# A change to a kernel

A Trainium2 kernel in raw Bass. Each change is traced through the code before it is run; then its result is given, and at the end why.

## The inputs

From the reference program:

~~~python
kernel_name = 'mk_metaformer_d2_conv_nchw256_r2_cfa984'
~~~

The reference program's inputs, by name, type and shape:

~~~text
x: float32 [8, 128, 64, 64]
L0_conv_w1: float32 [32, 128]
L0_conv_b1: float32 [32]
L0_conv_wd: float32 [32, 1, 3, 3]
L0_conv_bd: float32 [32]
L0_conv_w2: float32 [72, 32]
L0_conv_b2: float32 [72]
L0_ffn_W_gat: float32 [128, 16]
L0_ffn_att_src: float32 [4, 4]
L0_ffn_att_dst: float32 [4, 4]
L0_ffn_b_gat: float32 [16]
L0_ffn_ln_gamma: float32 [16]
L0_ffn_ln_beta: float32 [16]
L0_ffn_W1: float32 [4, 128, 256]
L0_ffn_b1: float32 [4, 256]
L0_ffn_W2: float32 [4, 256, 128]
L0_ffn_b2: float32 [4, 128]
L0_ffn_edge_index: int32 [2, 524288]
L1_conv_ln_w: float32 [128]
L1_conv_ln_b: float32 [128]
L1_conv_skip_scale: float32 [1]
L1_conv_proj_w: float32 [128, 128]
L1_conv_proj_b: float32 [128]
L1_conv_W_in: float32 [16, 132]
L1_conv_conv_w: float32 [96, 1, 3]
L1_conv_conv_b: float32 [96]
L1_conv_dt_bias: float32 [4]
L1_conv_A_log: float32 [4]
L1_conv_D: float32 [4]
L1_conv_rms_w: float32 [32]
L1_conv_W_out: float32 [32, 16]
L1_ffn_W_gat: float32 [128, 16]
L1_ffn_att_src: float32 [4, 4]
L1_ffn_att_dst: float32 [4, 4]
L1_ffn_b_gat: float32 [16]
L1_ffn_ln_gamma: float32 [16]
L1_ffn_ln_beta: float32 [16]
L1_ffn_W1: float32 [4, 128, 256]
L1_ffn_b1: float32 [4, 256]
L1_ffn_W2: float32 [4, 256, 128]
L1_ffn_b2: float32 [4, 128]
L1_ffn_edge_index: int32 [2, 524288]
~~~

## The kernel

This version passes the check below. Parts that the changes do not touch are left out, as marked.

~~~python
import numpy as np
import concourse.bass as bass
from concourse import mybir
from contextlib import ExitStack
f32=mybir.dt.float32
u32=mybir.dt.uint32
i32=mybir.dt.int32
bf16=mybir.dt.bfloat16
ALU=mybir.AluOpType
ACT=mybir.ActivationFunctionType
AX=mybir.AxisListType
P=128
# ... lines 13 to 23 left out
    def start(self, eng): eng.sem_inc(self.sem, LEAD)
    def of(self, eng, i): eng.wait_ge(self.sem, i+LEAD+1)
    def before(self, eng, i, buffers): eng.wait_ge(self.sem, i+LEAD+1-buffers)
class Room:
# ... lines 28 to 30 left out
    def sb(self,n,s,d=f32):
        return self.ctx.enter_context(self.nc.sbuf_tensor(f"{self.tag}_{n}",s,d))
    def pb(self,n,s,d=f32):
        return self.ctx.enter_context(self.nc.psum_tensor(f"{self.tag}_{n}",s,d))
    def sem(self,n): return self.nc.alloc_semaphore(f"{self.tag}_{n}")
    def flags(self,names): return [Flag(self.sem(n)) for n in names.split()]
# ... lines 37 to 39 left out
class Stores:
    def __init__(self, room, name):
        self.sems=room.pair(name)
        self.done,=room.flags(name+"_done")
    def start(self, eng): self.done.start(eng)
# ... lines 45 to 51 left out
    def of(self, k, par): return self.sems[par][k%2]
# ... lines 53 to 71 left out
class Norm:
    def __init__(self, nc, room, name, mean_w, eps, source, arrived, dest, dest_free):
# ... lines 74 to 79 left out
        self.logged,=room.flags(name+"_logged")
        self.mean=room.pb(name+"_mean",[P,T])
        self.var=room.pb(name+"_var",[P,T])
        self.averaged,self.centred,self.squared,self.spread,self.scaled,self.normed=room.flags(
            " ".join(name+"_"+s for s in ("averaged","centred","squared","spread","scaled","normed")))
    def pe_start(self,pe):
        self.averaged.start(pe)
        self.spread.start(pe)
# ... lines 88 to 90 left out
    def act_start(self,act):
        self.squared.start(act)
        self.scaled.start(act)
# ... lines 94 to 98 left out
    def pe_var(self,pe,i,par):
        self.squared.of(pe,i)
        self.logged.before(pe,i,1)
        self.nc.tensor.matmul(self.var[:,:],self.mean_w,self.sq[:,par,:],start=True,stop=True).then_inc(self.spread.sem,1)
    def dve_centre(self,dve,i,par):
# ... lines 104 to 106 left out
        self.nc.vector.tensor_tensor(self.cen[:,par,:],self.source(i,par),self.mean[:,:],ALU.subtract).then_inc(self.centred.sem,1)
    def act_square(self,act,i,par):
        self.centred.of(act,i)
        self.spread.before(act,i,2)
        self.nc.scalar.activation(self.sq[:,par,:],self.cen[:,par,:],ACT.Square).then_inc(self.squared.sem,1)
    def act_root(self,act,i,par):
        self.spread.of(act,i)
# ... lines 114 to 116 left out
        self.nc.scalar.activation(self.rstd[:,par,:],self.log[:,par,:],ACT.Exp,scale=-0.5).then_inc(self.scaled.sem,1)
    def dve_scale(self,dve,i,par):
        self.scaled.of(dve,i)
        self.dest_free(dve,i,par)
        self.nc.vector.tensor_tensor(self.dest(i,par),self.cen[:,par,:],self.rstd[:,par,:],ALU.mult).then_inc(self.normed.sem,1)
def lagged(eng, n, stages, base=0, last_first=False, order=None):
# ... lines 123 to 125 left out
    def step(k, par):
        for j,stage in order:
            if isinstance(k,int) and not 0<=k-j<n: continue
            i=k-j if isinstance(base,int) and base==0 else base+(k-j)
# ... lines 130 to 136 left out
COLS=E//P
HI=256
# ... lines 139 to 143 left out
BLK=64
# ... lines 145 to 163 left out
    return tile.rearrange("p ("+" ".join(names)+") -> p "+" ".join(names),**sizes)[tuple(index)]
class Keep:
    def __init__(self, room):
        self.blkf=room.sb("blkf",[P,HI])
        self.blki=room.sb("blki",[P,HI],u32)
        self.ends=room.sb("ends",[P,2])
        self.first=room.sb("first",[P,1],u32)
        self.hasf=room.sb("hasf",[P,HI])
        self.last_row=room.sb("last_row",[P,HI],u32)
        self.start_row=room.sb("start_row",[P,HI],u32)
class Ordering:
    NS=COLS//BLK
    MERGES=range(BITS+1,BITS+LOGP+1)
    PRE=sum(4*k for k in range(1,BITS))+2*BITS
    def __init__(self, nc, r, edges, src_dram, dst_dram, keep):
        self.nc,self.edges,self.src_dram,self.dst_dram,self.keep=nc,edges,src_dram,dst_dram,keep
        self.ei=r.sb("ei",[P,2,COLS],i32)
        self.keys=[r.sb(f"keys{k}",[P,COLS]) for k in range(2)]
        self.pid_i=r.sb("pid_i",[P,P],i32)
        self.ident=r.sb("ident",[P,P])
        self.tri=r.sb("tri",[P,P])
        self.iota_i=r.sb("iota_i",[P,HI],i32)
        self.iota=r.sb("iota",[P,HI],bf16)
        self.odd_i=r.sb("odd_i",[P,1],i32)
        self.sign=r.sb("sign",[P,1])
        self.samp=r.sb("samp",[P,self.NS],i32)
        self.slo=r.sb("slo",[P,self.NS])
        self.shi=r.sb("shi",[P,self.NS])
        self.part=r.sb("part",[P,self.NS],i32)
        self.ohi=r.sb("ohi",[P,2,P],bf16)
        self.olo=r.sb("olo",[P,2,HI],bf16)
        self.zf=r.sb("zf",[P,HI])
# ... lines 196 to 203 stand in the diff
        self.hots,self.counted,self.side,self.step=r.sem("hots"),r.sem("counted"),r.sem("side"),r.sem("step")
    @staticmethod
    def half(tile,h): return tile[:,h*HALFC:(h+1)*HALFC]
    @staticmethod
    def merge_ops(k):
        return (4*(k-BITS), 16, 2, 28 if k<BITS+LOGP else 14)
    def ops_before(self,k): return self.PRE+sum(sum(self.merge_ops(m)) for m in range(BITS+1,k))
    def sync(self,sp):
        sp.dma_start(self.ei[:,:,:],self.edges.rearrange("a (p c) -> p a c",p=P)).then_inc(self.ei_in,16)
    def pool(self,pool):
        pool.iota(self.pid_i[:,:],pattern=[[1,P]],base=0,channel_multiplier=-1).then_inc(self.iotas,1)
        pool.iota(self.odd_i[:,:],pattern=[[0,1]],base=0,channel_multiplier=1).then_inc(self.iotas,1)
        pool.iota(self.iota_i[:,:],pattern=[[1,HI]],base=0,channel_multiplier=0).then_inc(self.iotas,1)
    def vector(self,dve):
        nc,V,keys,ei,made,cmpd,half,merge_ops=self.nc,self.nc.vector,self.keys,self.ei,self.made,self.cmpd,self.half,self.merge_ops
        laid,step,keep,counted=self.laid,self.step,self.keep,self.counted
        dve.wait_ge(self.iotas,3)
        V.tensor_scalar(self.ident[:,:],self.pid_i[:,:],0,None,ALU.is_equal)
        V.tensor_scalar(self.tri[:,:],self.pid_i[:,:],0,None,ALU.is_gt)
        V.tensor_copy(self.iota[:,:],self.iota_i[:,:])
        V.memset(self.zf[:,:],0.0)
        V.tensor_single_scalar(self.odd_i[:,:],self.odd_i[:,:],1,ALU.bitwise_and).then_inc(made,1)
        dve.wait_ge(made,1)
        V.tensor_scalar(self.sign[:,:],self.odd_i[:,:],-2.0,1.0,ALU.mult,ALU.add).then_inc(made,1)
        dve.wait_ge(self.ei_in,16)
        V.tensor_scalar(ei[:,1,:],ei[:,1,:],float(HI),None,ALU.add).then_inc(made,1)
        dve.wait_ge(made,3)
        V.tensor_single_scalar(ei[:,1,:],ei[:,1,:],15,ALU.logical_shift_left).then_inc(made,1)
        dve.wait_ge(made,4)
        V.tensor_tensor(ei[:,0,:],ei[:,0,:],ei[:,1,:],ALU.bitwise_or).then_inc(made,1)
        dve.wait_ge(made,5)
# ... lines 235 to 238 left out
        def order(a,b,low,high,falls=False,into=None):
            low_to,high_to=into or (low(b),high(b))
            V.tensor_tensor(low_to,low(a),high(a),ALU.max if falls else ALU.min).then_inc(cmpd,1)
            V.tensor_tensor(high_to,low(a),high(a),ALU.min if falls else ALU.max).then_inc(cmpd,1)
# ... lines 243 to 292 left out
                    at=cur[0]
                    for s,m in enumerate(range(6,-1,-1)):
                        dve.wait_ge(cmpd,n[0] if s else joined)
                        a,b=half(keys[at],h),half(keys[1-at],h)
                        order(a,b,lambda t: part_of(t,{m:0},BITS-1),lambda t: part_of(t,{m:1},BITS-1))
                        at=1-at
                cur[0]=at
        SORTED=self.ops_before(BITS+LOGP+1)
        assert n[0]==SORTED and cur[0]==self.final()
        done=keys[cur[0]]
        other=keys[1-cur[0]]
        dve.wait_ge(cmpd,SORTED)
        k_=[0]
        def do(ins):
            k_[0]+=1
            ins.then_inc(step,1)
            dve.wait_ge(step,k_[0])
        do(V.tensor_single_scalar(other[:,:].bitcast(i32),done[:,:].bitcast(i32),15,ALU.logical_shift_right))
        V.tensor_single_scalar(ei[:,0,:],done[:,:].bitcast(i32),32767,ALU.bitwise_and).then_inc(self.lists,1)
        do(V.tensor_scalar(self.samp[:,:],other[:,:].bitcast(i32).rearrange("p (b w) -> p b w",w=BLK)[:,:,BLK-1],-float(HI),None,ALU.add))
        dve.wait_ge(self.lists,1)
        do(V.tensor_scalar(done[:,:],other[:,:].bitcast(i32),-float(HI),None,ALU.add))
        dve.sem_inc(self.lists,1)
        V.tensor_copy(keep.ends[:,0:1],done[:,0:1])
        V.tensor_copy(keep.ends[:,1:2],done[:,COLS-1:COLS])
        V.tensor_copy(keep.first[:,:],done[:,0:1])
        do(V.tensor_single_scalar(self.part[:,:],self.samp[:,:],8,ALU.logical_shift_right))
        do(V.tensor_copy(self.shi[:,:],self.part[:,:]))
        do(V.tensor_single_scalar(self.part[:,:],self.samp[:,:],HI-1,ALU.bitwise_and))
        do(V.tensor_copy(self.slo[:,:],self.part[:,:]))
        for c in range(self.NS):
            if c>=2: dve.wait_ge(counted,c-1)
# ... lines 325 to 335 stand in the diff
        cur=(sum(range(1,BITS))+BITS)%2
        for k in self.MERGES: cur=(cur+1+k-BITS+1+4+1+7)%2
        return cur
    def tensor(self,pe):
        nc,keys,cmpd,laid,half=self.nc,self.keys,self.cmpd,self.laid,self.half
        pe.wait_ge(self.ready,1)
        cur=(sum(range(1,BITS))+BITS)%2
        units=0
        def turn_half(h,at,after):
            nonlocal units
            pe.wait_ge(cmpd,after)
            for u in range(HALFC//(UNIT*P)):
                if units>=BANKS: pe.wait_ge(laid,units-BANKS+1)
                for b in range(UNIT):
                    c=h*HALFC+(u*UNIT+b)*P
                    last=nc.tensor.transpose(self.turn[:,units%BANKS,b,:],keys[at][:,c:c+P],self.ident[:,:])
                last.then_inc(self.turned,1)
                units+=1
        for k in self.MERGES:
            turned_ops,upper,meet,lower=self.merge_ops(k)
            before=self.ops_before(k)
            if k==BITS+1: turn_half(0,cur,before), turn_half(1,cur,before)
            else: turn_half(0,cur,before-14), turn_half(1,cur,before)
            cur=(cur+1+k-BITS)%2
            turn_half(0,cur,before+turned_ops//2)
            turn_half(1,cur,before+turned_ops)
# ... lines 362 to 370 stand in the diff
        cur=(sum(range(1,BITS))+BITS)%2
        units=0
        def lay(h,at,flip=None):
            nonlocal units
            for u in range(HALFC//(UNIT*P)):
                act.wait_ge(self.turned,units+1)
                got_=turn[:,units%BANKS,:,:].rearrange("p b c -> p (b c)")
                to=keys[at][:,h*HALFC+u*UNIT*P:h*HALFC+(u+1)*UNIT*P]
                if flip is None:
                    last=nc.scalar.copy(to,got_)
                else:
                    for (o,w,period,sg) in flip:
                        if w==period:
                            pick=lambda t: t
                        else:
                            pick=lambda t: t.rearrange("p (g x) -> p g x",x=period)[:,:,o:o+w]
                        last=nc.scalar.activation(pick(to),pick(got_),ACT.Copy,scale=sg)
                last.then_inc(self.laid,1)
                units+=1
        for k in self.MERGES:
            q=1<<(k-BITS-1)
            if k<BITS+LOGP: flip=[(0,q,4*q,1.0),(q,2*q,4*q,-1.0),(3*q,q,4*q,1.0)]
            else: flip=[(0,q,2*q,1.0),(q,q,2*q,-1.0)]
            for h in range(2): lay(h,1-cur,flip)
            cur=(cur+1+k-BITS)%2
            for h in range(2): lay(h,1-cur)
            cur=(cur+1+4+1+7)%2
        act.wait_ge(self.lists,1)
        nc.scalar.dma_start(self.src_dram,self.ei[:,0,:]).then_inc(self.lists_out,16)
        act.wait_ge(self.lists,2)
        nc.scalar.dma_start(self.dst_dram.rearrange("(p b) w -> p (b w)",p=P),self.keys[self.final()][:,:]).then_inc(self.lists_out,16)
    def stored(self,eng): eng.wait_ge(self.lists_out,32)
def sort_edges(nc, edges, src_dram, dst_dram, keep, clear, tag):
    with ExitStack() as ctx:
        ctx.enter_context(nc.cleanup_on_exit())
        r=Room(nc,ctx,tag)
        o=Ordering(nc,r,edges,src_dram,dst_dram,keep)
# ... lines 408 to 430 left out
class Bounds:
    FETCH=4
    TURNS=HI//4
    def __init__(self, nc, r, dst_dram, keep):
        self.nc,self.dst_dram,self.keep=nc,dst_dram,keep
# ... lines 436 to 446 left out
        self.sideP=r.pb("edge",[P,1])
# ... lines 448 to 450 left out
    def pool(self,pool):
        pool.iota(self.pid_i[:,:],pattern=[[1,P]],base=0,channel_multiplier=-1).then_inc(self.iotas,1)
        pool.iota(self.node_i[:,:],pattern=[[1,HI]],base=0,channel_multiplier=HI).then_inc(self.iotas,1)
        for i in range(self.TURNS):
# ... lines 455 to 458 left out
            for k in range(self.FETCH):
                c=i*self.FETCH+k
                pool.indirect_dma_start(self.got[:,par,k,:],None,self.dst_dram,bass.IndirectOffsetOnAxis(ap=self.keep.blki[:,c:c+1],axis=0)).then_inc(self.fetched[par],16)
    def vector_start(self,dve):
        V=self.nc.vector
        dve.wait_ge(self.iotas,2)
        V.tensor_scalar(self.shift[:,:],self.pid_i[:,:],1,None,ALU.is_equal)
# ... lines 466 to 468 left out
    def turn(self,dve,i,par):
        V=self.nc.vector
        dve.wait_ge(self.fetched[par],(i-par)*8*self.FETCH+16*self.FETCH)
        V.tensor_tensor(self.le[:,par,:,:],self.got[:,par,:,:],self.node[:,bass.ds(i*self.FETCH,self.FETCH)].unsqueeze(2).broadcast_to([P,self.FETCH,BLK]),ALU.is_le).then_inc(self.compared,1)
        dve.wait_ge(self.compared,i+1)
        V.tensor_reduce(self.within[:,bass.ds(i*self.FETCH,self.FETCH)],self.le[:,par,:,:],AX.X,ALU.add)
    def vector_end(self,dve):
        V,keep=self.nc.vector,self.keep
        n=[0]
        def do(ins):
            n[0]+=1
            ins.then_inc(self.tail,1)
            dve.wait_ge(self.tail,n[0])
        do(V.memset(self.start[:,:],0.0))
        do(V.scalar_tensor_tensor(self.end[:,:],keep.blkf[:,:],float(BLK),self.within[:,:],ALU.mult,ALU.add))
# ... lines 484 to 486 left out
        do(V.tensor_copy(self.start[:,0:1],self.sideP[:,:]))
        do(V.tensor_tensor(keep.hasf[:,:],self.end[:,:],self.start[:,:],ALU.is_gt))
        do(V.tensor_scalar(keep.last_row[:,:],self.end[:,:],-1.0,0.0,ALU.add,ALU.max))
        do(V.tensor_scalar(self.tmp[:,:],keep.hasf[:,:],-1.0,-1.0,ALU.mult,ALU.subtract))
        do(V.tensor_tensor(self.tmp[:,:],self.tmp[:,:],self.spare[:,:],ALU.mult))
        do(V.tensor_tensor(self.start[:,:],self.start[:,:],keep.hasf[:,:],ALU.mult))
        do(V.tensor_tensor(keep.start_row[:,:],self.tmp[:,:],self.start[:,:],ALU.add))
    def tensor_end(self,pe):
        pe.wait_ge(self.ended,1)
        self.nc.tensor.matmul(self.sideP[:,:],self.shift[:,:],self.end[:,HI-1:HI],start=True,stop=True).then_inc(self.moved,1)
# ... lines 497 to 499 left out
def involution(nc, x, w1, b1, wd, w2, bd, b2, pick, ones, x_out, beside, tag="c"):
    with ExitStack() as ctx:
# ... lines 502 to 520 left out
        yP=r.pb("yP",[96,T])
        kP=r.pb("kP",[GK,T])
        eP=[r.pb(f"eP{k}",[P,T]) for k in range(3)]
# ... lines 524 to 528 left out
        squeezed,padded,kernels,biased,added=r.flags("squeezed padded kernels biased added")
        spreadk=r.sem("spread_k")
        times=r.sem("times")
        summed=r.sem("summed")
# ... lines 533 to 543 left out
        def _(sp):
# ... lines 545 to 551 left out
            def stores(b,ip):
                def store(j,par):
                    i=b*TPI+j
                    sp.wait_ge(summed,i*9+9)
# ... lines 556 to 583 left out
        def _(pe):
# ... lines 585 to 591 left out
            def image(b,ip):
# ... lines 593 to 605 left out
                def spread(i,j,par,ip):
# ... lines 607 to 610 left out
                tiles(pe,b,ip,kernel_of,spread)
# ... lines 612 to 636 left out
        def _(dve):
# ... lines 638 to 652 left out
            def image(b,ip):
# ... lines 654 to 656 left out
                def weigh(i,j,par,ip):
                    out.done.before(dve,i,2)
                    def multiply(k):
                        kh,kw=k//3,k%3
                        dve.wait_ge(spreadk,i*9+k+1)
                        if k>=3: dve.wait_ge(summed,i*9+k-2)
                        nc.vector.tensor_tensor(prod[:,k%3,:].rearrange("p (a b) -> p a b",b=W),eP[k%3][:,:].rearrange("p (a b) -> p a b",b=W),xn[ip][:,bass.ds(j*ROWS+kh,ROWS),kw:kw+W],ALU.mult).then_inc(times,1)
                    def add(k):
                        before=img[ip][:,bass.ds(j*T,T)] if k==0 else acc[:,par,:]
                        dve.wait_ge(times,i*9+k+4)
                        if k: dve.wait_ge(summed,i*9+k)
                        nc.vector.tensor_tensor(acc[:,par,:],before,prod[:,k%3,:],ALU.add).then_inc(summed,1)
# ... lines 669 to 673 left out
                    dve.wait_ge(summed,i*9+9)
                    nc.vector.sem_inc(added.sem,1)
                    bounds.turn(dve,i,par)
# ... lines 677 to 682 left out
def heads(nc, x, wg, att, ones, xn_out, table, tag="h"):
    with ExitStack() as ctx:
# ... lines 685 to 692 left out
        hp=[r.pb(f"hp{k}",[P,4,HW]) for k in range(2)]
# ... lines 694 to 698 left out
        rows,copied=r.flags("rows copied")
# ... lines 700 to 741 left out
        def _(act):
# ... lines 743 to 746 left out
            def body(i,par):
                rows.of(act,i)
                t_stores.done.before(act,i,2)
                nc.scalar.copy(hs[:,par,:,:],hp[par][:,:,:]).then_inc(copied.sem,1)
# ... lines 751 to 764 left out
COLS=E//P
HI=256
HW=24
GHALF=16
C=128
NF=20
FAR=1e30
SEND=32
GROUP=64
class Gather:
# ... lines 775 to 792 left out
                self.store(sp,t,par)
                self.load(sp,t*2+par+2,par)
        for par in range(2): self.store(sp,COLS//(2*GHALF)-1,par)
        for par in range(2): sp.wait_ge(self.stored[par],8*COLS//GHALF)
    def tile_stored(self,eng,i):
        for s in self.stored: eng.wait_ge(s,(i+1)*(8*C//GHALF))
    def fetch(self,pool,i,par,first):
        pool.wait_ge(self.ring_in[par],(i-par)*8+16)
        pool.sem_inc(self.gate,1)
        if not first:
            pool.wait_ge(self.stored[par],(i-par)*8)
            pool.sem_inc(self.gate,1)
        for k in range(GHALF):
            pool.indirect_dma_start(self.got[:,par,k,:],None,self.table,bass.IndirectOffsetOnAxis(ap=self.ring[:,par,k:k+1].bitcast(u32),axis=0)).then_inc(self.gathered.of(k,par),16)
    def pool(self,pool):
        self.fetch(pool,0,0,True)
        self.fetch(pool,1,1,True)
        with pool.Fori(1,COLS//(2*GHALF)) as t:
            for par in range(2): self.fetch(pool,t*2+par,par,False)
def attention(nc, keep, src, dst, ad, table, rows_d, state_d, bgat, gamma, beta, eye, gates, beside=None, tag="g"):
    with ExitStack() as ctx0:
        ctx0.enter_context(nc.cleanup_on_exit())
        r0=Room(nc,ctx0,tag)
        nodes=r0.sb("nodes",[P,HI,HW])
        ident=r0.sb("eye",[P,P])
        tail=r0.sb("tail",[P,HW])
        with ExitStack() as ctx:
            ctx.enter_context(nc.cleanup_on_exit())
            r=Room(nc,ctx,tag+"1")
            order=beside(Room(nc,ctx,tag+"s")) if beside else None
            g=Gather(nc,r,src,table,rows_d)
            rowfirst=r.sb("rowfirst",[P,HW])
# ... lines 825 to 837 stand in the diff
            send_gate=r.sem("send_gate")
            first_in=r.sem("first_in")
            d_in=r.pair("d_in")
            e_in=r.pair("e_in")
# ... lines 842 to 848 stand in the diff
            str_=state_d.rearrange("(p c) f -> p c f",p=P)
            block=ctx.enter_context(nc.Block())
            @block.sync
            def _(sp):
                sp.dma_start(nodes[:,:,:],table.rearrange("(p n) f -> p n f",p=P)).then_inc(n_in,16)
                sp.dma_start(ident[:,:],eye).then_inc(n_in,16)
                if order: order.sync(sp)
                g.sync(sp)
            @block.gpsimd
            def _(pool):
                if order: order.pool(pool)
                pool.wait_ge(n_in,32)
                pool.sem_inc(send_gate,1)
                for i in range(HI//SEND):
                    par=i%2
                    if i>=2:
                        pool.wait_ge(sent[par],(i-par)//2*SEND*16)
                        pool.sem_inc(send_gate,1)
                    for k in range(i*SEND,(i+1)*SEND):
                        pool.indirect_dma_start(ad,bass.IndirectOffsetOnAxis(ap=keep.start_row[:,k:k+1],axis=0),nodes[:,k,20:24],None).then_inc(sent[par],16)
                pool.indirect_dma_start(rowfirst[:,:],None,table,bass.IndirectOffsetOnAxis(ap=keep.first[:,:],axis=0)).then_inc(first_in,16)
                g.pool(pool)
# ... lines 871 to 877 stand in the diff
                        nc.scalar.dma_start(ds[:,0,1:C+1],dstc[:,0:C]).then_inc(d_in[0],16)
                    else:
                        spread.before(act,i,2)
                        nc.scalar.dma_start(ds[:,par,:],dstc[:,bass.ds(i*C-1,C+1)]).then_inc(d_in[par],16)
# ... lines 882 to 890 stand in the diff
                for s in out_in: act.wait_ge(s,N//2*16)
                if order: order.stored(act)
            @block.vector
            def _(dve):
                if order: order.vector(dve)
                V=nc.vector
                for f in (same,broken,known,shaped,leaky,topped,fallen,shifted,spread,summed): f.start(dve)
                def tile(i,par):
                    begin=isinstance(i,int) and i==0
# ... lines 900 to 940 stand in the diff
                V.tensor_copy(tail[:,:],out[:,1,C,:])
            if order: block.tensor(order.tensor)
        with ExitStack() as ctx:
            ctx.enter_context(nc.cleanup_on_exit())
            r=Room(nc,ctx,tag+"2")
            NR=25
            tot=r.sb("tot",[P,HI,HW])
            meta=r.sb("meta",[P,3,HW])
            tops=r.sb("tops",[P,NF])
            joins=r.sb("joins",[NF,4,P])
            row=r.sb("row",[NF,10,P])
            flag=r.sb("flag",[1,P])
            bring=r.sb("bring",[P,NR])
            node_i=r.sb("node_i",[P,3],i32)
            node=r.sb("node",[P,2])
            count_i=r.sb("count_i",[P,HI],i32)
            count=r.sb("count",[P,HI])
            to_row=r.sb("to_row",[P,P])
            to_col=r.sb("to_col",[P,HI])
            moving=r.sb("moving",[P,2,2,HI])
            carried=r.sb("carried",[P,HI,NF])
            ctop=r.sb("ctop",[P,HI,4])
            cflag=r.sb("cflag",[P,HI])
            self4=r.sb("self4",[P,HI,4])
            top=r.sb("top",[P,HI,4])
            hasbrk=r.sb("hasbrk",[P,HI])
            par3=r.sb("par",[P,3,16])
            eps=r.sb("eps",[P,1])
            m1=r.sb("m1",[P,GROUP,4])
            mt=r.sb("mt",[P,GROUP,4])
            x3=r.sb("x3",[P,3,GROUP,4])
            big=r.sb("big",[P,GROUP,16])
# ... lines 973 to 981 left out
            rowsP=r.pb("rowsP",[NF,4,P])
            topsP=r.pb("topsP",[NF,P])
            colP=r.pb("colP",[P,2,32])
            movedP=[r.pb(f"movedP{k}",[P,2,HI]) for k in range(2)]
# ... lines 986 to 1010 left out
            def _(pool):
                pool.iota(count_i[:,:],pattern=[[1,HI]],base=0,channel_multiplier=0).then_inc(counting,1)
                for i in range(HI//GROUP):
# ... lines 1014 to 1016 left out
                    for k in range(i*GROUP,(i+1)*GROUP):
                        pool.indirect_dma_start(tot[:,k,:],None,state_d,bass.IndirectOffsetOnAxis(ap=keep.last_row[:,k:k+1],axis=0)).then_inc(fetched[i],16)
# ... lines 1019 to 1034 left out
            def _(act):
                nc.scalar.preload_act_table_set("natural_log_exp_and_others")
                turn=[0]
                def go(o,i,f,**kw):
                    turn[0]+=1
                    act.wait_ge(a_go,turn[0])
                    nc.scalar.activation(o,i,f,**kw).then_inc(a_done,1)
                go(row[:,5:7,:],row[:,5:7,:],ACT.Exp)
                for q in range(HI//GROUP):
                    go(x3[:,:,:,:],x3[:,:,:,:],ACT.Exp)
                    go(one[:,:],one[:,:],ACT.Ln,bias=eps[:,0:1])
                    go(one[:,:],one[:,:],ACT.Exp,scale=-0.5)
                    go(ex[:,:,:],ex[:,:,:],ACT.Exp)
            @block.vector
            def _(dve):
# ... lines 1050 to 1052 left out
                def do(ins):
                    n[0]+=1
                    ins.then_inc(step,1)
                    dve.wait_ge(step,n[0])
# ... lines 1057 to 1061 left out
                do(V.tensor_copy(meta[:,0,:],keep.ends[:,0:1].broadcast_to([P,HW])))
                do(V.tensor_copy(meta[:,1,:],keep.ends[:,1:2].broadcast_to([P,HW])))
                do(V.tensor_tensor(meta[:,2,:],meta[:,0,:],meta[:,1,:],ALU.is_equal))
                do(V.tensor_copy(tops[:,0:16].rearrange("p (h e) -> p h e",e=4),tail[:,20:24].unsqueeze(2).broadcast_to([P,4,4])))
# ... lines 1066 to 1071 left out
                do(V.tensor_tensor(joins[:,0,1:P],rowsP[:,0,1:P],joins[:,2,0:P-1],ALU.is_equal))
# ... lines 1073 to 1075 left out
                do(V.tensor_scalar(row[:,0,:],joins[:,0,:],-1.0,FAR,ALU.add,ALU.mult))
                do(V.tensor_scalar(row[:,1,:],joins[:,1,:],-1.0,FAR,ALU.add,ALU.mult))
# ... lines 1078 to 1080 left out
                do(V.tensor_tensor_scan(row[:,4,:],row[:,1,:],row[:,2,:],-FAR,ALU.add,ALU.max))
                do(V.memset(row[:,7,0:1],-FAR))
                do(V.tensor_copy(row[:,7,1:P],row[:,4,0:P-1]))
                do(V.tensor_tensor(row[:,7,:],row[:,7,:],row[:,1,:],ALU.add))
                do(V.tensor_tensor(row[:,5,:],row[:,7,:],row[:,4,:],ALU.subtract))
                do(V.tensor_tensor(row[:,6,:],row[:,2,:],row[:,4,:],ALU.subtract))
# ... lines 1087 to 1094 left out
                do(V.tensor_copy(node_i[:,0:1],keep.ends[:,0:1]))
# ... lines 1096 to 1098 left out
                do(V.tensor_scalar(to_row[:,:],count[:,0:P],node[:,0:1],None,ALU.is_equal))
                do(V.tensor_scalar(to_col[:,:],count[:,:],node[:,1:2],None,ALU.is_equal))
# ... lines 1101 to 1105 left out
                def send(k):
                    if k>=2: dve.wait_ge(moved,k-1)
                    for f in range(2*k,min(2*k+2,NR)):
                        ins=V.tensor_scalar(moving[:,k%2,f%2,:],to_col[:,:],bring[:,f:f+1],None,ALU.mult)
                    ins.then_inc(put,1)
                def take(k):
                    dve.wait_ge(moved,k+1)
                    if k<10: ins=V.tensor_copy(carried[:,:,2*k:2*k+2],movedP[k%2][:,:,:].rearrange("p f n -> p n f"))
                    elif k<12: ins=V.tensor_copy(ctop[:,:,2*k-20:2*k-18],movedP[k%2][:,:,:].rearrange("p f n -> p n f"))
                    else: ins=V.tensor_copy(cflag[:,:],movedP[k%2][:,0,:])
                    ins.then_inc(used,1)
# ... lines 1117 to 1122 left out
                bc=lambda a,w: a.unsqueeze(2).broadcast_to([P,HI,w])
                do(V.tensor_scalar(cflag[:,:],cflag[:,:],-1.0,FAR,ALU.add,ALU.mult))
# ... lines 1125 to 1128 left out
                do(V.tensor_scalar(hasbrk[:,:],keep.hasf[:,:],-1.0,FAR,ALU.add,ALU.mult))
# ... lines 1130 to 1132 left out
                b4=lambda a: a.unsqueeze(3).broadcast_to([P,G,4,4])
                bg=lambda a,w: a.unsqueeze(2).broadcast_to([P,G,w])
                par=lambda k: par3[:,k,:].unsqueeze(1).broadcast_to([P,G,16])
                def group(q):
# ... lines 1137 to 1140 left out
                    V.tensor_tensor(x3[:,0,:,:],m1[:,:,:],mt[:,:,:],ALU.subtract)
                    V.tensor_tensor(x3[:,1,:,:],ctop[:,s,:],mt[:,:,:],ALU.subtract)
                    do(V.tensor_tensor(x3[:,2,:,:],self4[:,s,:],mt[:,:,:],ALU.subtract))
# ... lines 1144 to 1159 left out
                    do(V.tensor_tensor(big[:,:,:],big[:,:,:],bg(one[:,:],16),ALU.subtract))
# ... lines 1161 to 1185 left out
                    do(V.tensor_tensor(ex[:,:,:],sc[:,:,:],cmp[:,:].unsqueeze(1).broadcast_to([P,4,G]),ALU.subtract))
# ... lines 1187 to 1190 left out
                    do(V.tensor_tensor(gt[:,:,s],ex[:,:,:],cmp[:,:].unsqueeze(1).broadcast_to([P,4,G]),ALU.mult))
# ... lines 1192 to 1195 left out
def experts(nc, x, xn, gates, w1, b1, w2, b2, x_out, beside=None, tag="f"):
    with ExitStack() as ctx:
# ... lines 1198 to 1209 left out
        hP=[r.pb(f"hP{k}",[P,2,T]) for k in range(2)]
        oP=[r.pb(f"oP{k}",[P,T]) for k in range(2)]
# ... lines 1212 to 1216 left out
        up,active,down,gated,summed=r.flags("up active down gated summed")
# ... lines 1218 to 1226 left out
        def _(sp):
# ... lines 1228 to 1233 left out
            def store(i,par):
                summed.of(sp,i*EX+EX-1)
# ... lines 1236 to 1290 left out
        def _(dve):
            gated.start(dve)
            summed.start(dve)
            if bounds: bounds.vector_start(dve)
            dve.wait_ge(w_in,64)
            def tile(i,par,more):
# ... lines 1297 to 1299 left out
                for e in range(EX):
# ... lines 1301 to 1304 left out
                    if e: summed.of(dve,u-1)
                    nc.vector.tensor_tensor(acc[:,par,:],xt[:,par,:] if e==0 else acc[:,par,:],part[:,e%2,:],ALU.add).then_inc(summed.sem,1)
                if bounds: bounds.turn(dve,i,par)
# ... lines 1308 to 1312 left out
def mamba_in(nc, x, lnw, lnb, wdt, dtb, ones, xs_out, dt_out, tag="m1"):
    with ExitStack() as ctx:
# ... lines 1315 to 1330 left out
        dP=r.pb("dP",[NDT,T])
# ... lines 1332 to 1337 left out
        affine,stepped,lined,sized,decayed,logged,softened=r.flags("affine stepped lined sized decayed logged softened")
# ... lines 1339 to 1368 left out
        def _(act):
# ... lines 1370 to 1375 left out
            def softplus(i,par):
# ... lines 1377 to 1382 left out
                nc.scalar.activation(soft[:,par,:],mag[:,par,:],ACT.Exp,scale=-1.0).then_inc(decayed.sem,1)
# ... lines 1384 to 1387 left out
        def _(dve):
# ... lines 1389 to 1396 left out
            def scale(i,par):
# ... lines 1398 to 1404 left out
            lagged(dve,TILES,[lambda i,p:n1.dve_centre(dve,i,p),lambda i,p:n1.dve_scale(dve,i,p),lambda i,p:n2.dve_centre(dve,i,p),scale,soften],order=[3,1,2,0,4])
# ... lines 1406 to 1421 left out
K=32
# ... lines 1423 to 1427 left out
def mamba_core(nc, xs, dt, wx, wb, wc, wz, cw, cb, alog_row, alog_col, dcol, consts, y_out, tag="m2"):
    with ExitStack() as ctx:
# ... lines 1430 to 1438 left out
        ds=r.sb("ds",[P,1])
        tri=r.sb("tri",[P,K])
        after=r.sb("after",[P,P])
        same=r.sb("same",[P,P])
# ... lines 1443 to 1445 left out
        keep=r.sb("keep",[P,T])
# ... lines 1447 to 1451 left out
        X,Bc,Cc,Z=[r.sb(n,[P,2,T]) for n in ("X","B","C","Z")]
# ... lines 1453 to 1476 left out
        pj=[r.pb(f"pj{k}",[P,T]) for k in range(2)]
        sg=[r.pb(f"sg{k}",[P,T]) for k in range(2)]
        GP=r.pb("G",[P,T])
        SPs=r.pb("S",[P,T])
        YP=r.pb("Y",[P,T])
        YO=r.pb("YO",[P,T])
# ... lines 1483 to 1492 left out
        stored,=r.flags("stored")
        pT,pA,pX,pB,pC,pZ,segs,gs,ss,cds,ys,yos=r.flags("pT pA pX pB pC pZ segs gs ss cds ys yos")
        stepped,hX,hB,hC,hZ,exs,cde,eas,scop,xbs,pbs=r.flags("stepped hX hB hC hZ exs cde eas scop xbs pbs")
        dtt,dat,rs,scn,sX,sB,sC,sZ,xtt,btt,xd,gm,dec,ms,d0,tm,pb0,s1,sts,car,yy1,yy2,yy3=r.flags("dtt dat rs scn sX sB sC sZ xtt btt xd gm dec ms d0 tm pb0 s1 sts car yy1 yy2 yy3")
        block=ctx.enter_context(nc.Block())
        V,A,TE=nc.vector,nc.scalar,nc.tensor
        def images(eng, stages, begin=None):
            with eng.Fori(0,B) as b:
                if begin: begin(b)
                lagged(eng,UNITS,stages,base=b*UNITS,last_first=True)
        @block.sync
        def _(sp):
            small=((cws[:,:,:],cw.partition_broadcast(P)),(wzs[:,:,:],wz),(hb[:,:],cb),(arow[:,:],alog_row.partition_broadcast(P)),(acol[:,:],alog_col),(ds[:,:],dcol))
            for d,s in small: sp.dma_start(d,s).then_inc(w_in,16)
            for d,n in ((tri[:,:],"tri"),(after[:,:],"after"),(same[:,:],"same"),(blk[:,:],"block"),(place[:,:,:],"place"),(expand[:,:,:],"expand"),(keep[:,:],"keep"),(perm[:,:],"perm")):
# ... lines 1508 to 1545 left out
        def _(pe):
            for f in (pT,pA,pX,pB,pC,pZ,segs,gs,ss,cds,ys,yos): f.start(pe)
# ... lines 1548 to 1563 left out
            def middle(i,q):
                dat.of(pe,i)
                yy1.before(pe,i,1)
                TE.matmul(YO[:,0:CH*H],same[:,:],dAT[:,q,:],start=True,stop=True).then_inc(cds.sem,1)
# ... lines 1568 to 1580 left out
                last.then_inc(gs.sem,1)
# ... lines 1582 to 1610 left out
        def _(act):
# ... lines 1612 to 1614 left out
            A.activation(arow[:,:],arow[:,:],ACT.Exp)
            A.activation(acol[:,:],acol[:,:],ACT.Exp).then_inc(aexp,1)
            act.wait_ge(w_ready,1)
            def halves(i,q):
                pA.of(act,i)
                scn.before(act,i,2)
                A.activation(dA[:,q,:],pj[1][:,:],ACT.Copy,scale=acol[:,0:1]).then_inc(stepped.sem,1)
                for k,(p,bank,flag,used) in enumerate(((pX,0,hX,sX),(pB,1,hB,sB),(pC,0,hC,sC),(pZ,1,hZ,sZ))):
# ... lines 1623 to 1625 left out
                    A.activation(half[:,k,:],pj[bank][:,:],ACT.Identity,scale=0.5,**kw)
                    A.activation(tan[:,k,:],pj[bank][:,:],ACT.Tanh,scale=0.5,**kw).then_inc(flag.sem,1)
            def middle(i,q):
# ... lines 1629 to 1631 left out
                A.activation(cd[:,:],YO[:,0:CH*H],ACT.Exp).then_inc(cde.sem,1)
                ms.before(act,i,1)
                dec.before(act,i,1)
                for c in range(4):
                    segs.of(act,i*4+c)
                    A.activation(EX[:,c*16:c*16+16,:],sg[c%2][:,:].rearrange("p (a l) -> p a l",l=K),ACT.Exp).then_inc(exs.sem,1)
                scn.of(act,i)
                yy1.before(act,i,2)
                A.activation(EA[:,q,:],ac[:,q,:],ACT.Exp).then_inc(eas.sem,1)
                xd.of(act,i)
                ys.before(act,i,2)
                for s in range(SP):
                    last=A.activation(XB[:,q,:,s,:],xdt[:,q,:].rearrange("p (a d) -> p a d",d=HD),ACT.Copy,scale=blk[:,s:s+1])
# ... lines 1645 to 1647 left out
                A.copy(S1[:,:,:],SPs[:,:].rearrange("p (c x) -> p x c",x=32)).then_inc(scop.sem,1)
                sts.of(act,i)
                yos.before(act,i,2)
                for s in range(SP):
                    last=A.activation(PB[:,q,1:CH,:,s,:],ST[:,q,:].rearrange("p (h x c) -> p c h x",h=H,c=CH)[:,0:CH-1,:,:],ACT.Copy,scale=blk[:,s:s+1])
# ... lines 1653 to 1655 left out
        def _(dve):
# ... lines 1657 to 1672 left out
            trib=lambda n: tri[:,:].unsqueeze(1).broadcast_to([P,n,K])
            def ahead(i,q):
# ... lines 1675 to 1680 left out
                V.tensor_tensor(dAT[:,q,:].rearrange("p (c h) -> p c h",h=H),d,arow[:,:].unsqueeze(1).broadcast_to([P,CH,H]),ALU.mult).then_inc(dat.sem,1)
                dat.of(dve,i)
                segs.of(dve,i*4-1)
                V.tensor_tensor(R[:,:,:],dAT[:,q,:].unsqueeze(2).broadcast_to([P,CH*H,K]),trib(CH*H),ALU.mult).then_inc(rs.sem,1)
                stepped.of(dve,i)
                eas.before(dve,i,2)
                V.tensor_tensor_scan(ac[:,q,:],keep[:,:],dA[:,q,:],0.0,ALU.mult,ALU.add).then_inc(scn.sem,1)
                for k,(h_,s_,o) in enumerate(((hX,sX,X),(hB,sB,Bc),(hC,sC,Cc),(hZ,sZ,Z))):
                    h_.of(dve,i)
                    if k==0: ys.before(dve,i,2)
                    if k==1: gs.before(dve,i,2)
# ... lines 1692 to 1703 left out
                V.tensor_tensor(xdt[:,q,:].rearrange("p (c h d) -> p c h d",h=H,d=HD),XT[:,:].rearrange("p (c h d) -> p c h d",h=H,d=HD),d.unsqueeze(3).broadcast_to([P,CH,H,HD]),ALU.mult).then_inc(xd.sem,1)
            def middle(i,q):
# ... lines 1706 to 1708 left out
                V.tensor_tensor(xdec[:,:].rearrange("p (a d) -> p a d",d=HD),xdt[:,q,:].rearrange("p (a d) -> p a d",d=HD),EX[:,:,K-1:K].broadcast_to([P,CH*H,HD]),ALU.mult).then_inc(dec.sem,1)
                gs.of(dve,i)
# ... lines 1711 to 1714 left out
                V.tensor_tensor(M[:,q,:,:].rearrange("p (c h) l -> p c h l",h=H),EX[:,:,:].rearrange("p (c h) l -> p c h l",h=H),Gm[:,:].rearrange("p (c l) -> p c l",l=K).unsqueeze(2).broadcast_to([P,CH,H,K]),ALU.mult).then_inc(ms.sem,1)
# ... lines 1716 to 1718 left out
                V.tensor_copy(D0[:,:,1:CH].rearrange("p (h x) c -> p h x c",h=H),cv[:,:,1:CH].unsqueeze(2).broadcast_to([P,H,HD,CH-1])).then_inc(d0.sem,1)
                s1.before(dve,i,1)
                car.before(dve,i,1)
                V.tensor_tensor(tmp[:,:].rearrange("p (h x) -> p h x",h=H),carry[:,q,:].rearrange("p (h x) -> p h x",h=H),cv[:,:,0:1].broadcast_to([P,H,HD]),ALU.mult).then_inc(tm.sem,1)
                yos.before(dve,i,2)
                V.tensor_tensor(PB[:,q,0,:,:,:],carry[:,q,:].rearrange("p (h x) -> p h x",h=H).unsqueeze(2).broadcast_to([P,H,SP,HD]),blk[:,:].unsqueeze(1).unsqueeze(3).broadcast_to([P,H,SP,HD]),ALU.mult).then_inc(pb0.sem,1)
# ... lines 1725 to 1747 left out
            def begin(b):
# ... lines 1749 to 1751 left out
            images(dve,[ahead,middle,finish],begin)
def core_consts():
    p=np.arange(P)
    f=np.float32
    tri=(p[:,None]%K<=np.arange(K)[None]).astype(f)
    same=(p[:,None]//32==p[None]//32).astype(f)
    after=(same*(p[:,None]%32>p[None]%32)).astype(f)
# ... lines 1759 to 1768 left out
    keep=np.ones((P,T),f)
    keep[:,::K]=0
    return dict(tri=tri,after=after,same=same,block=block,place=place,expand=expand,keep=keep,perm=perm)
# ... lines 1772 to 1789 left out
def mamba_out(nc, y, xs, x, wo, rms, skip, lnw, lnb, pw, pb, same_mean, ones, x_out, tag="m3"):
    with ExitStack() as ctx:
# ... lines 1792 to 1808 left out
        pbs=r.sb("pb",[P,1])
# ... lines 1810 to 1812 left out
        rP=r.pb("rP",[P,2,T])
        oP=r.pb("oP",[P,T])
        qP=r.pb("qP",[P,T])
# ... lines 1816 to 1821 left out
        squared,meaned,logged,rooted,scaled,mixed,skipped,affine,projected,added=r.flags("squared meaned logged rooted scaled mixed skipped affine projected added")
# ... lines 1823 to 1825 left out
        def _(sp):
            for d,s in ((wos[:,:,:],wo),(rm[:,:],rms),(sk[:,:],skip.partition_broadcast(P)),(lw[:,:],lnw),(lb[:,:],lnb),(pws[:,:],pw),(pbs[:,:],pb),(sm[:,:],same_mean),(mw[:,:],ones)):
                sp.dma_start(d,s).then_inc(w_in,16)
            with sp.Fori(0,B) as b:
                with sp.Fori(0,TPI//2) as t:
                    for par in range(2):
                        i=b*TPI+t*2+par
                        scaled.before(sp,i,2)
# ... lines 1834 to 1837 left out
        def _(pe):
# ... lines 1839 to 1848 left out
            def mix(i,par):
                scaled.of(pe,i)
# ... lines 1851 to 1860 left out
        def _(act):
# ... lines 1862 to 1869 left out
            def root(i,par):
                meaned.of(act,i)
                rooted.before(act,i,1)
                scaled.before(act,i,2)
# ... lines 1874 to 1877 left out
                nc.scalar.activation(rs[:,par,:,:],rs[:,par,:,:],ACT.Exp,scale=-0.5).then_inc(rooted.sem,1)
            lagged(act,TILES,[square,root,lambda i,p:None,lambda i,p:nm.act_square(act,i,p),lambda i,p:nm.act_root(act,i,p)],last_first=True)
        @block.vector
        def _(dve):
            nm.dve_start(dve)
            for f in (scaled,skipped,affine,added): f.start(dve)
# ... lines 1884 to 1888 left out
            def scale(i,par):
                rooted.of(dve,i)
                mixed.before(dve,i,2)
                nc.vector.tensor_tensor(yn[:,par,:,:],yt[:,par,:,:],rs[:,par,:,:],ALU.mult).then_inc(scaled.sem,1)
# ... lines 1893 to 1906 left out
            lagged(dve,TILES,[scale,add_skip,lambda i,p:nm.dve_centre(dve,i,p),norm,add_x],last_first=True)
# ... lines 1908 to 1938 left out
def build(nc, a, out):
# ... lines 1940 to 1948 left out
    def attend(l,beside=None):
        attention(nc,keep[l],src[l],dst[l],ad[l],table,rows,state,a[f"bgat{l}"],a[f"gamma{l}"],a[f"beta{l}"],a["c_eye"],gates,beside,tag=f"g{l}")
    def feed(l,x,x_out,beside=None):
        experts(nc,x,xn,gates,a[f"w1_{l}"],a[f"b1_{l}"],a[f"w2_{l}"],a[f"b2_{l}"],x_out,beside,tag=f"f{l}")
    def bounds(l): return lambda room: Bounds(nc,room,dst[l],keep[l])
    with ExitStack() as ctx:
        keep=[Keep(Room(nc,ctx,f"k{l}")) for l in range(2)]
        sort_edges(nc,a["edges0"],src[0],dst[0],keep[0],ad,tag="s0")
        involution(nc,a["x"],a["cw1"],a["cb1"],a["cwd"],a["cw2"],a["cbd"],a["cb2"],a["c_pick"],a["c_ones"],x1,bounds(0))
        project(0,x1)
        attend(0,lambda room: Ordering(nc,room,a["edges1"],src[1],dst[1],keep[1]))
# ... lines 1960 to 1963 left out
        mamba_out(nc,y,xs,x2,a["wo"],a["rms"],a["skip"],a["lnw"],a["lnb"],a["pw"],a["pb"],a["c_same_mean"],a["c_ones"],x3)
# ... lines 1965 to 1967 left out
def laid_out(i):
# ... lines 1969 to 2000 left out
    a["pb"]=col(i[p+"proj_b"])
# ... lines 2002 to 2026 left out
~~~

## The check

Each version is built for the chip and then run in the instruction-level simulator with its race detector on. The run must end, and the outputs must be finite and agree with the reference within bounds. A version can fail by a data race, a semaphore race, a deadlock, NaN or inf, wrong values, a read of memory that it has not written, or a refusal by the build. The simulator fills memory that was never written with NaN and refuses most reads of bytes that still belong to an earlier tile. The race detector takes semaphore waits and drains, with what follows from them, as order. Queue order serves between TensorE's matmuls and transposes, except in the row-tile case below; on another engine it does not order a compute instruction's write after an earlier compute instruction's read, whatever the distance. It also counts as data races, when nothing orders them, two engines on one PSUM bank and 32-partition quadrant, reads included; two matmuls from different row tiles of one tiling mode into one bank and quadrant; and two Pool instructions in which different Q7 cores both read or both write the same 16 partitions, the cores being counted from each operand's start partition. A wait on an engine's compute instruction covers its earlier compute instructions. Most reads of SBUF or PSUM bytes last written under another tensor's name are refused, padding included.

## Change 1, to the kernel above

~~~diff
--- before.py
+++ after.py
@@ -196,8 +196,8 @@
         self.cnt=r.sb("cnt",[P,HI])
         self.incl=r.sb("incl",[P,HI])
         self.turn=r.pb("turn",[P,BANKS,UNIT,P])
-        self.cntP=r.pb("cntP",[P,HI])
-        self.sideP=r.pb("sideP",[P,1])
+        self.cntP=self.turn[:,1,0:2,:].rearrange("p a b -> p (a b)")
+        self.sideP=self.turn[:,0,0,0:1]
         self.ei_in,self.iotas,self.made,self.ready=r.sem("ei_in"),r.sem("iotas"),r.sem("made"),r.sem("ready")
         self.cmpd,self.turned,self.laid=r.sem("cmpd"),r.sem("turned"),r.sem("laid")
         self.lists,self.lists_out=r.sem("lists"),r.sem("lists_out")
@@ -325,11 +325,11 @@
             V.tensor_scalar(self.ohi[:,c%2,:],self.iota[:,0:P],self.shi[:,c:c+1],None,ALU.is_equal)
             V.tensor_scalar(self.olo[:,c%2,:],self.iota[:,:],self.slo[:,c:c+1],None,ALU.is_equal).then_inc(self.hots,1)
         dve.wait_ge(counted,self.NS)
-        do(V.tensor_copy(self.cnt[:,:],self.cntP[:,:]))
+        do(V.tensor_copy(self.cnt[:,:],self.cntP))
         do(V.tensor_tensor_scan(self.incl[:,:],self.cnt[:,:],self.zf[:,:],0.0,ALU.add,ALU.add))
         dve.sem_inc(self.side,1)
         dve.wait_ge(self.side,2)
-        do(V.tensor_scalar(keep.blkf[:,:],self.incl[:,:],self.sideP[:,0:1],None,ALU.add))
+        do(V.tensor_scalar(keep.blkf[:,:],self.incl[:,:],self.sideP,None,ALU.add))
         do(V.tensor_scalar(keep.blkf[:,:],keep.blkf[:,:],float(NBLK-1),None,ALU.min))
         do(V.tensor_copy(keep.blki[:,:],keep.blkf[:,:]))
     def final(self):
@@ -362,9 +362,9 @@
             cur=(cur+1+4+1+7)%2
         for c in range(self.NS):
             pe.wait_ge(self.hots,c+1)
-            nc.tensor.matmul(self.cntP[:,:],self.ohi[:,c%2,:],self.olo[:,c%2,:],start=(c==0),stop=(c==self.NS-1)).then_inc(self.counted,1)
+            nc.tensor.matmul(self.cntP,self.ohi[:,c%2,:],self.olo[:,c%2,:],start=(c==0),stop=(c==self.NS-1)).then_inc(self.counted,1)
         pe.wait_ge(self.side,1)
-        nc.tensor.matmul(self.sideP[:,0:1],self.tri[:,:],self.incl[:,HI-1:HI],start=True,stop=True).then_inc(self.side,1)
+        nc.tensor.matmul(self.sideP,self.tri[:,:],self.incl[:,HI-1:HI],start=True,stop=True).then_inc(self.side,1)
     def scalar(self,act):
         nc,keys,turn=self.nc,self.keys,self.turn
         act.wait_ge(self.ready,1)
@@ -825,13 +825,15 @@
             gs=r.sb("gs",[P,2,C,HW])
             ed=r.sb("ed",[P,2,C,4])
             ds=r.sb("ds",[P,2,C+1])
-            cont=r.sb("cont",[P,C])
-            brk=r.sb("brk",[P,C])
-            pr=r.sb("pr",[P,2,C,4])
+            prc=r.sb("prc",[P,2,4])
             z=r.sb("z",[P,C,4])
             u=r.sb("u",[P,C,4])
             d=r.sb("d",[P,C,4])
-            dd=r.sb("dd",[P,C,4])
+            seam=r.pb("seam",[P,2,C])
+            cont,brk=seam[:,0,:],seam[:,1,:]
+            adm=r.pb("adm",[P,C,4])
+            low=r.pb("low",[P,C,4])
+            wP=r.pb("wP",[P,C,4])
             out=r.sb("out",[P,2,C+1,HW])
             n_in=r.sem("n_in")
             sent=r.pair("sent")
@@ -842,7 +844,7 @@
             g_in=r.pair("g_in")
             out_in=r.pair("out_in")
             began=r.sem("began")
-            same,broken,known,shaped,leaky,topped,fallen,shifted,weighed,spread,summed=r.flags("same broken known shaped leaky topped fallen shifted weighed spread summed")
+            same,broken,known,shaped,scaled,leaky,topped,kept,fallen,shifted,weighed,spread,summed=r.flags("same broken known shaped scaled leaky topped kept fallen shifted weighed spread summed")
             N=COLS//C
             dstc=dst.rearrange("(p b) w -> p (b w)",p=P)
             edr=ad[0:E,:].rearrange("(p c) f -> p c f",p=P)
@@ -871,7 +873,7 @@
             @block.scalar
             def _(act):
                 if order: order.scalar(act)
-                weighed.start(act)
+                for f in (scaled,kept,weighed): f.start(act)
                 for s in sent: act.wait_ge(s,HI//2*16)
                 def tile(i,par):
                     if isinstance(i,int) and i==0:
@@ -882,9 +884,15 @@
                     nc.scalar.dma_start(ed[:,par,:,:],edr[:,bass.ds(i*C,C),:]).then_inc(e_in[par],16)
                     g.tile_stored(act,i)
                     nc.scalar.dma_start(gs[:,par,:,:],rows_d[:,bass.ds(i*C,C),:]).then_inc(g_in[par],16)
+                    shaped.of(act,i)
+                    nc.scalar.activation(low[:,:,:],z[:,:,:],ACT.Copy,scale=0.2).then_inc(scaled.sem,1)
+                    topped.of(act,i)
+                    if not (isinstance(i,int) and i==0): nc.scalar.copy(out[:,par,0,20:24],out[:,1-par,C,20:24])
+                    nc.scalar.copy(out[:,par,1:C+1,20:24],adm[:,:,:]).then_inc(kept.sem,1)
                     shifted.of(act,i)
+                    nc.scalar.activation(wP[:,:,:],u[:,:,:],ACT.Exp)
                     nc.scalar.activation(out[:,par,1:C+1,16:20],u[:,:,:],ACT.Exp)
-                    nc.scalar.activation(dd[:,:,:],d[:,:,:],ACT.Exp).then_inc(weighed.sem,1)
+                    nc.scalar.activation(low[:,:,:],d[:,:,:],ACT.Exp).then_inc(weighed.sem,1)
                     summed.of(act,i)
                     nc.scalar.dma_start(str_[:,bass.ds(i*C,C),:],out[:,par,1:C+1,:]).then_inc(out_in[par],16)
                 paired(act,N,tile,peel=True)
@@ -900,41 +908,42 @@
                     early=isinstance(i,int) and i<2
                     if begin: V.memset(ds[:,0,0:1],-1.0).then_inc(began,1), dve.wait_ge(began,1)
                     landed(dve,d_in,i,par)
-                    V.tensor_tensor(cont[:,:],ds[:,par,1:C+1],ds[:,par,0:C],ALU.is_equal).then_inc(same.sem,1)
+                    V.tensor_tensor(cont,ds[:,par,1:C+1],ds[:,par,0:C],ALU.is_equal).then_inc(same.sem,1)
                     same.of(dve,i)
-                    V.tensor_scalar(brk[:,:],cont[:,:],-1.0,FAR,ALU.add,ALU.mult).then_inc(broken.sem,1)
+                    V.tensor_scalar(brk,cont,-1.0,FAR,ALU.add,ALU.mult).then_inc(broken.sem,1)
                     landed(dve,e_in,i,par)
                     if begin:
                         dve.wait_ge(first_in,16)
                         V.tensor_copy(ed[:,0,0,:],rowfirst[:,20:24]).then_inc(began,1)
                         dve.wait_ge(began,2)
                     for h in range(4):
-                        ins=V.tensor_tensor_scan(pr[:,par,:,h],cont[:,:],ed[:,par,:,h],0.0 if begin else pr[:,1-par,C-1,h:h+1],ALU.mult,ALU.add)
+                        ins=V.tensor_tensor_scan(adm[:,:,h],cont,ed[:,par,:,h],0.0 if begin else prc[:,1-par,h:h+1],ALU.mult,ALU.add)
                     ins.then_inc(known.sem,1)
                     known.of(dve,i)
+                    V.tensor_copy(prc[:,par,:],adm[:,C-1,:])
                     landed(dve,g_in,i,par)
-                    V.tensor_tensor(z[:,:,:],gs[:,par,:,16:20],pr[:,par,:,:],ALU.add).then_inc(shaped.sem,1)
-                    shaped.of(dve,i)
-                    V.scalar_tensor_tensor(z[:,:,:],z[:,:,:],0.2,z[:,:,:],ALU.mult,ALU.max).then_inc(leaky.sem,1)
+                    V.tensor_tensor(z[:,:,:],gs[:,par,:,16:20],adm[:,:,:],ALU.add).then_inc(shaped.sem,1)
+                    scaled.of(dve,i)
+                    V.tensor_tensor(z[:,:,:],z[:,:,:],low[:,:,:],ALU.max).then_inc(leaky.sem,1)
                     leaky.of(dve,i)
                     broken.of(dve,i)
                     if not early: dve.wait_ge(out_in[par],(i-par)*8)
                     if begin: V.memset(out[:,0,0,20:24],-FAR)
-                    else: V.tensor_copy(out[:,par,0,20:24],out[:,1-par,C,20:24])
                     for h in range(4):
-                        ins=V.tensor_tensor_scan(out[:,par,1:C+1,20+h],brk[:,:],z[:,:,h],-FAR if begin else out[:,1-par,C,20+h:21+h],ALU.add,ALU.max)
+                        ins=V.tensor_tensor_scan(adm[:,:,h],brk,z[:,:,h],-FAR if begin else out[:,1-par,C,20+h:21+h],ALU.add,ALU.max)
                     ins.then_inc(topped.sem,1)
                     topped.of(dve,i)
-                    V.tensor_tensor(d[:,:,:],out[:,par,0:C,20:24],out[:,par,1:C+1,20:24],ALU.subtract).then_inc(fallen.sem,1)
-                    V.tensor_tensor(u[:,:,:],z[:,:,:],out[:,par,1:C+1,20:24],ALU.subtract)
+                    V.tensor_tensor(u[:,:,:],z[:,:,:],adm[:,:,:],ALU.subtract)
+                    kept.of(dve,i)
+                    V.tensor_tensor(d[:,:,:],out[:,par,0:C,20:24],adm[:,:,:],ALU.subtract).then_inc(fallen.sem,1)
                     fallen.of(dve,i)
-                    V.tensor_tensor(d[:,:,:],d[:,:,:],brk[:,:].unsqueeze(2).broadcast_to([P,C,4]),ALU.add).then_inc(shifted.sem,1)
+                    V.tensor_tensor(d[:,:,:],d[:,:,:],brk.unsqueeze(2).broadcast_to([P,C,4]),ALU.add).then_inc(shifted.sem,1)
                     weighed.of(dve,i)
-                    V.tensor_tensor(out[:,par,1:C+1,0:16].rearrange("p c (h e) -> p c h e",e=4),gs[:,par,:,0:16].rearrange("p c (h e) -> p c h e",e=4),out[:,par,1:C+1,16:20].unsqueeze(3).broadcast_to([P,C,4,4]),ALU.mult).then_inc(spread.sem,1)
+                    V.tensor_tensor(out[:,par,1:C+1,0:16].rearrange("p c (h e) -> p c h e",e=4),gs[:,par,:,0:16].rearrange("p c (h e) -> p c h e",e=4),wP[:,:,:].unsqueeze(3).broadcast_to([P,C,4,4]),ALU.mult).then_inc(spread.sem,1)
                     spread.of(dve,i)
                     for f in range(NF):
                         h=f//4 if f<16 else f-16
-                        ins=V.tensor_tensor_scan(out[:,par,1:C+1,f],dd[:,:,h],out[:,par,1:C+1,f],0.0 if begin else out[:,1-par,C,f:f+1],ALU.mult,ALU.add)
+                        ins=V.tensor_tensor_scan(out[:,par,1:C+1,f],low[:,:,h],out[:,par,1:C+1,f],0.0 if begin else out[:,1-par,C,f:f+1],ALU.mult,ALU.add)
                     ins.then_inc(summed.sem,1)
                     summed.of(dve,i)
                 paired(dve,N,tile,peel=True)
~~~

### Trace

1. Hunks in order.
- H1: `cntP` becomes `turn[:,1,0:2,:]` and `sideP` becomes `turn[:,0,0,0:1]`; two PSUM tensors go.
- H2, H3: the same names without re-slicing in `vector` and `tensor`.
- H4: SBUF `cont`, `brk`, `pr`, `dd` go; SBUF `prc` [P,2,4] comes; PSUM `seam` [P,2,C], `adm`, `low`, `wP` [P,C,4] come.
- H5, H6: flags `scaled`, `kept`, started by ACT.
- H7: ACT writes `low` twice, copies `out[..,20:24]`, writes `wP`.
- H8: DVE uses the PSUM tiles, writes `prc`, loses the `out[:,par,0,20:24]` copy and one `shaped.of`.

2. PSUM space. `adm`, `low`, `wP` are 128×4×4 = 2048 bytes each, `seam` is 2×128×4 = 1024 bytes: four banks. `turn` takes `BANKS` slots; `BANKS` and `UNIT` are left out. The passing code held `turn` plus two tensors, so `BANKS` ≤ 6 if a slot is one bank. The total fits for `BANKS` ≤ 4 and cannot be formed from the printed lines.

3. Aliases of `turn`. Do the count matmuls overwrite a slot ACT still reads? PE waits `pe.wait_ge(self.hots,c+1)`. DVE raises `hots` after `dve.wait_ge(cmpd,SORTED)`, and the last sort stages consume keys that ACT laid with `last.then_inc(self.laid,1)`. DVE's waits on `laid` lie in omitted lines 243 to 292, though `laid` is bound in `vector`; the final compares read those keys, so the passing sort needs that wait. `cntP` is 2×128 = 256 columns, equal to `HI`. The first matmul has `start=(c==0)`, clearing slot 1's bits. `sideP` in slot 0 is written after `pe.wait_ge(self.side,1)`, which follows the `do` copy of `cntP`, and is read after `dve.wait_ge(self.side,2)`. Both aliases are ordered and written before they are read.

4. Operand legality. The Trainium skill, "PSUM — Partial Sum Buffer", allows a VectorE instruction at most one PSUM tensor input, pointer scalars excepted. First scan: `cont` PSUM, `ed` SBUF, `prc` scalar. `z` add: `gs`, `adm`. Max: `z`, `low`. Second scan: `brk`, `z`. `u`: `z`, `adm`. `d`: `out`, `adm`, then `d`, `brk`. Spread: `gs`, `wP`. Last scans: `low`, `out`. One PSUM input each, and every PSUM write is fp32.

5. Flag arithmetic. `of(i)` waits for i+LEAD+1; `scaled` and `kept` start at LEAD on ACT and rise once per tile. Tile 0 order: DVE `shaped` → ACT `scaled` → DVE `leaky`, `topped` → ACT `kept` → DVE `fallen`, `shifted` → ACT `weighed` → DVE `summed` → ACT store. ACT issues its loads before `shaped.of`, which DVE needs first. The chain is linear for every tile up to N−1, with no cycle.

6. `low` across engines. ACT writes it after `shaped.of(act,i)`; the previous readers, tile i−1's last scans, were waited with `summed.of(act,i-1)`. DVE reads after `scaled.of`. ACT's second write follows `shifted.of`, covering the max; DVE reads after `weighed.of`. The two ACT writes are separated by `kept` → DVE → `shifted`. The turns alternate cleanly.

7. `z`. The max overwrites `z` after `scaled.of(dve,i)`, which implies both `shaped` and ACT's read. The removed `shaped.of(dve,i)` is thereby replaced. max(z, 0.2z) is the old value.

8. `adm` rewrite by the second scans. Earlier readers in tile i: the `prc` copy and the `z` add, both before `leaky`; `leaky.of(dve,i)` covers them. Next tile's first scans overwrite `adm` after `summed.of(dve,i)`, which covers DVE's reads, and `kept.of` covered ACT's. `prc[:,par,:]` is written in tile 0 at par 0 and read in tile 1 as `prc[:,1-par]`, slot 0, behind `summed.of`.

9. `out[..,20:24]`. In tile i>0 ACT copies row C of the other slot into row 0. That row was written by ACT in tile i−1 with `kept`; DVE waited on it and raised `shifted`, which ACT waited on. The old store of `out[:,par]` is covered by `dve.wait_ge(out_in[par],(i-par)*8)`, before `topped`: tile 2 waits 16, tile 3 waits 16, tile 4 waits 32. Tile 0's memset of row 0 precedes `topped`. `kept` covers both copies before `d` reads rows 0:C. These SBUF accesses are ordered.

10. `adm` right after `topped`. Both engines are released by the same increment.
- DVE: `topped.of(dve,i)`, then `V.tensor_tensor(u[:,:,:],z[:,:,:],adm[:,:,:],ALU.subtract)`, and only then `kept.of(dve,i)`.
- ACT: `topped.of(act,i)`, then `nc.scalar.copy(out[:,par,1:C+1,20:24],adm[:,:,:]).then_inc(kept.sem,1)`.

Does any wait order the `u` instruction against the ACT copy? `u` carries no increment, and the first later DVE increment is `fallen`, after `kept.of`. ACT waits only `topped`, value LEAD+1 in tile 0, before the copy. DVE's wait on `kept` stands after `u`. In tile 0 ACT has no row-0 copy in front, so both reads start from the same event. Both cover all of `adm`: one bank, all four quadrants. The Trainium skill, "PSUM — Partial Sum Buffer", states that ScalarE and VectorE reads of one bank and quadrant collide even read against read, and the check counts this as a race. Nothing printed closes it.

11. Remaining places. `wP` is written after `shifted.of`, with tile i−1's spread covered by `summed.of(act,i-1)`, and read after `weighed.of`, the last of the three activations. `u` is covered by `shifted`. `seam` is touched by DVE only; its rewrite follows `summed.of`. `d` reads `adm` after `kept.of`, clear of ACT. Whether `seam`'s 1 KiB leaves `adm` bank aligned depends on the allocator and is left aside. The values match the old dataflow: `low` replaces `dd`, `wP` duplicates exp(u).

12. Weighing. The unordered DVE and ACT reads of `adm` in step 10 occur on every schedule from tile 0 of the first `attention`. The sort aliases before it appear ordered, resting partly on omitted waits, and a fault there would be the same class. A PSUM space refusal is possible only if `BANKS` exceeds 4, which the printed lines do not show. The forecast is a PSUM bank conflict reported as a data race.

Verdict before the run: it fails with a data race (chance of passing: 6 in 100).

### Result

The version failed with a data race.

~~~text
PsumBankConflict: PSUM bank conflict (core 0): Activation READ(g01_adm) and the earlier DVE READ(g01_adm) both use PSUM bank 5, partitions 0-31, and nothing orders them: the earlier instruction is DVE instruction #3305 and engine Activation is only synchronized with DVE instructions through #3304.
Prior Instruction I-8879 : DVE TensorTensor wait:S[g01_topped]>=3 out=[dt.float32@g01_u_set:[[512, 128], [1, 512]]] in=[dt.float32@g01_z_set:[[512, 128], [1, 512]], dt.float32@g01_adm_set:[[512, 128], [1, 512]]] op=AluOpType.subtract 
Current Instruction I-7438 : ACT TensorCopy wait:S[g01_topped]>=3 out=[dt.float32@g01_out_set+44:[[6192, 128], [24, 128], [1, 4]]] in=[dt.float32@g01_adm_set:[[512, 128], [1, 512]]]  update:S[g01_kept]++1
~~~

## Trying a fix

Step 10 of the trace found it. I-8879 is the DVE `u` subtraction, I-7438 the ACT copy of `adm` that raises `kept`; both wait only for `topped` at 3 and read bank 5. ACT is synchronized only through DVE #3304, one short of #3305.

~~~diff
--- before.py
+++ after.py
@@ -934,6 +934,6 @@
                     ins.then_inc(topped.sem,1)
                     topped.of(dve,i)
+                    kept.of(dve,i)
                     V.tensor_tensor(u[:,:,:],z[:,:,:],adm[:,:,:],ALU.subtract)
-                    kept.of(dve,i)
                     V.tensor_tensor(d[:,:,:],out[:,par,0:C,20:24],adm[:,:,:],ALU.subtract).then_inc(fallen.sem,1)
                     fallen.of(dve,i)
~~~

`u` now follows the ACT copy through `kept`. It still precedes `fallen` and `shifted`, so ACT reads a finished `u`, and no count changes. `kept` needs only `topped`, so no cycle arises. The other handovers of `adm`, `low` and `wP` alternate through flags. Bank 5 for `adm` fits `seam` in bank 4 and the last two tiles in 6 and 7. The remaining risk is a later conflict that the first one hid. Chance of passing: 90 in 100.

The patched version passed the check.

The run confirms that waiting for `kept` before the `u` subtraction closes the conflict, and that nothing else fails the check; the patched version was not run on a chip. This is a cure by real order. It gives up the overlap of that subtraction with ACT's copy and keeps the whole change. ACT's copy could instead wait for an increment on `u`. The forecast's banks for `seam`, `low` and `wP` are inferred; `BANKS` is left out.

## Why change 1 failed

The rule comes from the check and from the Trainium skill, "PSUM — Partial Sum Buffer": two engines must not touch one bank and quadrant at once, read against read included. Before the change both subtractions read `out` in SBUF and ACT had no such copy. A chip would be harmed where the two reads overlap in time: the same page reports a collision error and mostly wrong data for overlapping ScalarE and VectorE reads; this kernel on a chip is not run.

The trace in hindsight. Step 10 decided it and holds: the race it forecast between the two reads of `adm` is the one reported. Steps 2 and 3 rested on left-out lines (`BANKS`, `UNIT`, the waits on `laid`), and step 11 left bank alignment aside. The result settles these for the checker: the build accepted the PSUM space, and the patched version, which differs only in the moved wait, keeps the `turn` aliases and the `seam` allocation.

To carry over. When a change moves a tile from SBUF into PSUM, list every access by each engine to its bank and quadrants, accesses to other tiles there included, and check that any two from different engines are ordered, two reads included; one shared wait on the producer releases both readers at once.
